# A change to a kernel

A Trainium2 kernel in raw Bass. Each change is traced through the code before it is run; then its result is given, and at the end why.

## The inputs

The reference program's inputs, by name, type and shape:

~~~text
x: float32 [4, 512, 512]
ctx_512: float32 [4, 512, 128]
L0_xattn_q_norm_w: float32 [512]
L0_xattn_k_norm_w: float32 [128]
L0_xattn_w_out: float32 [512, 512]
L0_ffn_W_router: float32 [512, 8]
L0_ffn_W_gate: float32 [512, 1376]
L0_ffn_W_up: float32 [512, 1376]
L0_ffn_W_down: float32 [1376, 512]
L0_ffn_sA_gate: float32 [512, 8]
L0_ffn_sB_gate: float32 [8, 1376]
L0_ffn_sA_up: float32 [512, 8]
L0_ffn_sB_up: float32 [8, 1376]
L0_ffn_sA_down: float32 [1376, 8]
L0_ffn_sB_down: float32 [8, 512]
L0_ffn_A_gate: float32 [8, 512, 8]
L0_ffn_B_gate: float32 [8, 8, 1376]
L0_ffn_A_up: float32 [8, 512, 8]
L0_ffn_B_up: float32 [8, 8, 1376]
L0_ffn_A_down: float32 [8, 1376, 8]
L0_ffn_B_down: float32 [8, 8, 512]
L0_ffn_expert_bias: float32 [8]
L1_xattn_W_k: float32 [128, 128]
L1_xattn_b_k: float32 [128]
L1_xattn_ln_gamma: float32 [512]
L1_xattn_ln_beta: float32 [512]
L1_ffn_router_w: float32 [64, 512]
L1_ffn_w_gate: float32 [64, 512, 192]
L1_ffn_w_up: float32 [64, 512, 192]
L1_ffn_w_down: float32 [64, 192, 512]
~~~

## The kernel

This version passes the check below. Parts that the changes do not touch are left out, as marked.

~~~python
import concourse.bass as bass
from concourse import mybir
F32 = mybir.dt.float32
F32R = mybir.dt.float32r
BF16 = mybir.dt.bfloat16
U32 = mybir.dt.uint32
ALU = mybir.AluOpType
ACT = mybir.ActivationFunctionType
AX = mybir.AxisListType.X
P = 128
B, T, C = 4, 512, 512
NT = T // P
KC = C // P
H, G = 16, 4
HPG = H // G
HD = C // H
CKV = G * HD
ROT = HD // 2
E0, R0 = 8, 8
LR = R0 * (E0 + 1)
# ... lines 21 to 28 stand in the diff
NTOK = B * T
ROWS = NTOK + P
HROW = C + E1
EPS_LN, EPS_RMS, EPS_SIM = 1e-5, 1e-5, 1e-6
class Chain:
    def __init__(self, engine, sem, per, base=0):
        self.engine, self.sem, self.per, self.base, self.n = engine, sem, per, base, 0
    def __call__(self, instruction):
        self.n += 1
        instruction.then_inc(self.sem, 1)
        self.engine.wait_ge(self.sem, self.base + self.n)
    def end(self):
        assert self.n == self.per, (self.sem, self.n, self.per)
def build(nc, x, ctx_in, w, out, hx):
    place = {"at": 16896}
    def sb(name, shape, dt=F32):
        size = 1
        for s in shape[1:]:
            size *= s
        size = -(-size * mybir.dt.size(dt) // 32) * 32
        t = nc.alloc_sbuf_tensor_at(name, shape, dt, offset=place["at"])
        place["at"] += size
        assert place["at"] <= 229344, (name, place["at"])
        return t
    def sem(name):
        return nc.alloc_semaphore(name)
    PS = nc.alloc_psum_tensor("PS", [P, 8 * 512], F32)
    def bank(i, a=0, b=512, parts=P):
        return PS[0:parts, i * 512 + a:i * 512 + b]
    ident = sb("ident", [P, P])
    identb = sb("identb", [P, P], BF16)
    mask_qk = sb("mask_qk", [P, P], BF16)
    mask_kq = sb("mask_kq", [P, P], BF16)
    zrow = sb("zrow", [1, 512], BF16)
# ... lines 63 to 69 stand in the diff
    blockmask = sb("blockmask", [P, NT, P])
    sel = sb("sel", [P, HPG, P], F32R)
    cosw = sb("cosw", [P, NT, C])
    sinw = sb("sinw", [P, NT, C])
# ... lines 74 to 127 left out
    WRAW = [sb(f"WRAW{s}", [P, WCOLS]) for s in range(2)]
    WHI = [sb(f"WHI{s}", [P, WCOLS], F32R) for s in range(2)]
    WLO = [sb(f"WLO{s}", [P, WCOLS], F32R) for s in range(2)]
    SIL = sb("SIL", [P, T])
    HID = sb("HID", [P, T])
# ... lines 133 to 136 left out
    LXH = sb("LXH", [LR, 2, T], F32R)
# ... lines 138 to 172 left out
    names = ("x_loaded ctx_loaded end_sp end_pool end_act end_dve end_pe alone_dve alone_pool alone_pe alone_sp "
             "qab_ready q_ready k_pre norm_in norm_out ctxT_ps ctxT_sb kv_ps kv_act kv_dve "
             "stack_ready stack_T stack_sb_a stack_sb_d v_ready s_ps s_max nm_ready mt_ps rm_ready "
# ... lines 176 to 186 stand in the diff
    scattered = sem("scattered")
    setup_loaded, setup_dve, setup_act, dummy_rows = (sem(n) for n in (
        "setup_loaded", "setup_dve", "setup_act", "dummy_rows"))
    n_loads = [0]
    with nc.Block() as block:
        @block.sync
        def _(sp):
            loads = [(ident, w["ident"]), (identb, w["identb"]), (mask_qk, w["mask_qk"]),
                     (mask_kq, w["mask_kq"]), (iota8, w["iota8"]), (dummy, w["dummy"]),
                     (revt, w["revt"]), (blockmask, w["blockmask"]), (sel_raw, w["sel"]),
                     (cq, w["cos_q"]), (sq, w["sin_q"]), (ck, w["cos_k"]), (sk, w["sin_k"]),
                     (wo_raw, w["wo"]), (ac_raw, w["acat"]), (bd_raw, w["bdown"]),
                     (wk, w["wk"]), (rw, w["rw"])]
            for dst, src in loads:
                n = len(src.shape)
                sp.dma_start(dst[(slice(None),) * n], src).then_inc(setup_loaded, 16)
            sp.dma_start(bk_col[:, :], w["bk"].rearrange("(p a) -> p a", a=1)).then_inc(setup_loaded, 16)
            for dst, src, n in ((bk_row, w["bk"], CKV), (gam, w["gamma"], T), (bet, w["beta"], T),
                                (ebias, w["ebias"], E0), (wq_bc, w["wq"], C), (wkn_bc, w["wkn"], CKV)):
                sp.dma_start(dst[:, :], bcast(src, n)).then_inc(setup_loaded, 16)
            n_loads[0] = len(loads) + 7
            sp.wait_ge(setup_dve, 3)
            sp.dma_start(hx[NTOK:ROWS, :], ZR[:, :]).then_inc(dummy_rows, 16)
            sp.dma_start(out[NTOK:ROWS, :], ZR[:, 0:C]).then_inc(dummy_rows, 16)
            sp.wait_ge(dummy_rows, 32)
        @block.vector
        def _(dve):
            step = Chain(dve, setup_dve, None)
# ... lines 215 to 220 stand in the diff
                                                     (cosk, sink, wkn_bc, ck, sk, G)):
                    def heads(ap, a, b):
                        return ap.rearrange("p (h d) -> p h d", h=nh)[:, :, a:b]
                    def table(ap, a, b):
                        return ap[:, t, a:b].unsqueeze(1).broadcast_to([P, nh, b - a])
                    step(dve.tensor_tensor(heads(tab_c[:, t, :], 0, HD), heads(wt[:, :], 0, HD),
                                           table(c_, 0, HD), ALU.mult))
                    step(dve.tensor_tensor(heads(tab_s[:, t, :], 0, ROT), heads(wt[:, :], ROT, HD),
                                           table(s_, 0, ROT), ALU.mult))
                    step(dve.tensor_tensor(heads(tab_s[:, t, :], ROT, HD), heads(wt[:, :], 0, ROT),
                                           table(s_, ROT, HD), ALU.mult))
            dve.wait_ge(setup_act, 4)
            step(dve.tensor_tensor(woL[:, :, :], wo_raw[:, :, :], woH[:, :, :], ALU.subtract))
            step(dve.tensor_tensor(acL[:, :, :], ac_raw[:, :, :], acH[:, :, :], ALU.subtract))
            step(dve.tensor_tensor(bdL[:, :], bd_raw[:, :], bdH[:, :], ALU.subtract))
        @block.gpsimd
        def _(pool):
            for name in S:
                if name not in BY_DMA:
                    pool.sem_inc(S[name], 1)
            for name in M:
                pool.sem_inc(M[name], 1)
        @block.scalar
        def _(act):
            act.wait_ge(setup_loaded, 16 * n_loads[0])
            for dst, src in ((woH, wo_raw), (acH, ac_raw), (sel, sel_raw)):
                act.activation(dst[:, :, :], src[:, :, :], ACT.Copy).then_inc(setup_act, 1)
            act.activation(bdH[:, :], bd_raw[:, :], ACT.Copy).then_inc(setup_act, 1)
    DVE_B, POOL_B, ACT_B, DVE_G, POOL_G = KSTEPS["dve"], KSTEPS["pool"], KSTEPS["act"], KSTEPS["g_dve"], KSTEPS["g_pool"]
    def batch_start(engine, b):
        for name in ("end_sp", "end_pool", "end_act", "end_dve", "end_pe"):
# ... lines 252 to 257 stand in the diff
            with sp.Fori(0, B) as b:
                batch_start(sp, b)
                alone(sp, "sp")
                sp.dma_start(CTX[:, :, :], rows(ctx_in[bass.ds(b * T, T), :], NT)).then_inc(S["ctx_loaded"], 16)
# ... lines 262 to 269 stand in the diff
                sp.dma_start(WRAW[1][:, :], w["ffn"][P:2 * P, :]).then_inc(w_loaded[1], 16)
                with sp.Fori(1, NF // 2) as i:
                    load_w(2 * i, 0)
                    load_w(2 * i + 1, 1)
                load_w(NF - 1, 0)
                sp.wait_ge(S["key_ready"], 1 + b + 1)
                alone(sp, "sp")
                sp.dma_start(rows(hx[bass.ds(b * T, T), :], NT), HN[:, :, :]).then_inc(S["hx_stored"], 16)
                sp.dma_start(rows(out[bass.ds(b * T, T), :], NT), X[:, :, :]).then_inc(S["out_stored"], 16)
                sp.wait_ge(S["hx_stored"], 16 * (b + 1))
                sp.wait_ge(S["out_stored"], 16 * (b + 1))
                sp.sem_inc(S["end_sp"], 1)
        @block.gpsimd
        def _(pool):
            step = Chain(pool, S["pool_step"], POOL_B)
            with pool.Fori(0, B) as b:
# ... lines 286 to 292 left out
                for t in range(NT):
                    pool.wait_ge(S["qab_ready"], 1 + NT * b + t + 1)
                    pool.tensor_tensor(QR[:, t, :], QA[:, t, :], QB[:, t, :], ALU.add).then_inc(S["q_ready"], 1)
# ... lines 296 to 299 left out
                with pool.Fori(0, G) as g:
# ... lines 301 to 308 left out
                    pool.tensor_tensor(ks[:, :, :, 1, :], kin, ks[:, :, :, 0, :], ALU.subtract).then_inc(S["stack_ready"], 1)
                    for n in range(HPG):
# ... lines 311 to 314 left out
                        pool.tensor_tensor(qs[:, :, 1, :, :], qin, qs[:, :, 0, :, :], ALU.subtract).then_inc(S["stack_ready"], 1)
# ... lines 316 to 319 left out
                    pool.tensor_copy(V5[:, :, 0:HD], CTX[:, :, bass.ds(g * HD, HD)]).then_inc(S["v_ready"], 1)
# ... lines 321 to 323 left out
                def hidden(f, slot):
                    pool.wait_ge(S["hid_ready"], 1 + b * NF + f + 1)
                    pool.wait_ge(S["dn_ps"], 1 + b * NF + f - 1)
                    hid_split(slot)
                def hid_split(slot):
                    alone(pool, "pool")
                    pool.tensor_copy(HH[slot][:, :], HID[:, :]).then_inc(S["hh_ready"], 1)
                def hidden_tail(f, slot):
                    pool.wait_ge(S["hh_ready"], 1 + b * NF + f + 1)
                    pool.tensor_tensor(HL[slot][:, :], HID[:, :], HH[slot][:, :], ALU.subtract).then_inc(S["hl_ready"], 1)
                pool.wait_ge(S["hid_ready"], 1 + b * NF + 1)
                pool.wait_ge(S["dn_ps"], 1 + b * NF)
# ... lines 336 to 348 left out
        def _(act):
            with act.Fori(0, B) as b:
                batch_start(act, b)
                act.wait_ge(S["ctxT_ps"], 1 + b + 1)
                act.activation(XN[:, 0, :], bank(0), ACT.Copy).then_inc(S["ctxT_sb"], 1)
                act.wait_ge(S["kv_ps"], 1 + b + 1)
                act.activation(KVT[:, :], bank(1), ACT.Identity, bias=bk_col[:, 0:1]).then_inc(S["kv_act"], 1)
                with act.Fori(0, G) as g:
                    gi = b * G + g
                    for i, (item, dst) in enumerate(((0, KST), (1, QST[0]), (3, QST[2]))):
                        act.wait_ge(S["stack_T"], 1 + 5 * gi + item + 1)
                        act.activation(dst[:, :], bank(item), ACT.Copy).then_inc(S["stack_sb_a"], 1)
                    for j in range(NT):
                        act.wait_ge(S["st_ps"], 1 + NT * gi + j + 1)
                        n = (NT - j) * P
                        if j == 0:
                            src = PS[:, 4 * 512:8 * 512].rearrange("p (n q) -> p n q", n=HPG)
                        elif j == 1:
                            src = PS[:, 0:4 * 512].rearrange("p (n q) -> p n q", n=HPG)[:, :, 0:n]
                        elif j == 2:
                            src = PS[:, 4 * 512:6 * 512].rearrange("p (n q) -> p n q", n=HPG)
                        else:
                            src = bank(6).rearrange("p (n q) -> p n q", n=HPG)
                        act.activation(PTj(j), src, ACT.Exp).then_inc(S["pt_ready"], 1)
                for t in range(NT):
                    act.wait_ge(S["oT_ps"], 1 + NT * b + t + 1)
                    act.activation(OTH[:, :, t * P:(t + 1) * P], bank(t).rearrange("p (k q) -> p k q", k=KC),
                                   ACT.Copy).then_inc(S["oT_hi"], 1)
                act.wait_ge(S["op_ps"], 1 + NT * (b + 1))
                for t in range(NT):
                    act.wait_ge(S["xT_ps"], 1 + NT * b + t + 1)
                    act.activation(XTH[:, :, t * P:(t + 1) * P], bank(t).rearrange("p (k q) -> p k q", k=KC),
# ... lines 381 to 409 stand in the diff
                    act.wait_ge(S["xT3_ps"], 1 + NT * b + t + 1)
                    act.activation(XTF[:, :, t * P:(t + 1) * P], bank(t).rearrange("p (k q) -> p k q", k=KC),
                                   ACT.Copy).then_inc(S["xT3_sb"], 1)
                act.wait_ge(S["o1_ps"], 1 + b + 1)
                act.activation(OT1[:, :], bank(4), ACT.Copy, scale=float(C) ** -0.5).then_inc(S["o1_sb"], 1)
# ... lines 415 to 418 left out
                for t in range(NT):
                    act.wait_ge(S["xT4_ps"], 1 + NT * b + t + 1)
                    act.activation(XTF[:, :, t * P:(t + 1) * P], bank(4 + t).rearrange("p (k q) -> p k q", k=KC),
                                   ACT.Copy).then_inc(S["xT4_sb"], 1)
# ... lines 423 to 427 left out
        def _(dve):
            step = Chain(dve, S["dve_step"], DVE_B)
            gstep = Chain(dve, S["g_dve"], DVE_G)
            with dve.Fori(0, B) as b:
                step.base, step.n = b * DVE_B, 0
                batch_start(dve, b)
                def sig(instruction, name, value):
                    instruction.then_inc(S[name], 1)
                    dve.wait_ge(S[name], 1 + value)
# ... lines 437 to 452 left out
                dve.wait_ge(S["ctx_loaded"], 16 * (b + 1))
# ... lines 454 to 459 left out
                dve.wait_ge(S["x_loaded"], 16 * (b + 1))
# ... lines 461 to 491 left out
                with dve.Fori(0, G) as g:
# ... lines 493 to 497 left out
                    for i, (t, lo) in enumerate(((3, 0), (2, 4), (1, 0), (0, 2))):
                        dve.wait_ge(S["s_ps"], 1 + NT * gi + i + 1)
                        n = (t + 1) * P
                        if t >= 2:
                            src = PS[:, lo * 512:(lo + 4) * 512].rearrange("p (n k) -> p n k", n=HPG)[:, :, 0:n]
                        else:
                            src = PS[:, lo * 512:lo * 512 + HPG * n].rearrange("p (n k) -> p n k", n=HPG)
# ... lines 505 to 576 left out
                for t in range(NT):
                    ins = dve.tensor_tensor(LG[:, t, :, :], PA[:, t, E0:PJ].rearrange("p (h r) -> p h r", h=2),
                                            WX[:, t, :].unsqueeze(1).broadcast_to([P, 2, LR]), ALU.mult)
                    if t < NT - 1:
# ... lines 581 to 610 stand in the diff
                dve.wait_ge(S["ld_hi"], 1 + b + 1)
                sig(dve.tensor_tensor(LDL[:, :], bank(3, parts=LR), LDH[:, :], ALU.subtract), "ld_lo", b + 1)
                for t in range(NT):
                    dve.wait_ge(S["ffn_ps"], 1 + NT * b + t + 1)
                    sig(dve.tensor_tensor(X[:, t, :], bank(4 + t), X[:, t, :], ALU.add), "x2_ready", NT * b + t + 1)
# ... lines 616 to 652 left out
                sig(dve.tensor_scalar(MK[:, :, :], SR[:, :, :], 0.0, None, ALU.is_lt), "mk_ready", b + 1)
                step(dve.tensor_tensor(SR[:, :, :], MK[:, :, :], SC[:, :, :], ALU.mult))
                step(dve.tensor_reduce(sm[2][:, :], SR[:, :, :], AX, ALU.add))
                step(dve.tensor_scalar(sm[3][:, :], sm[2][:, :], 1e-20, None, ALU.add))
                step(dve.reciprocal(sm[2][:, :], sm[3][:, :]))
# ... lines 658 to 664 stand in the diff
        @block.tensor
        def _(pe):
            def three(dst, a, b_, first, last, **kw):
                pe.matmul(dst, a[0], b_[0], start=first, stop=False, **kw)
                pe.matmul(dst, a[0], b_[1], start=False, stop=False, **kw)
                return pe.matmul(dst, a[1], b_[0], start=False, stop=last, **kw)
            with pe.Fori(0, B) as b:
                batch_start(pe, b)
                pe.wait_ge(S["ctx_loaded"], 16 * (b + 1))
# ... lines 674 to 686 left out
                with pe.Fori(0, G) as g:
# ... lines 688 to 723 left out
                    pe.transpose(bank(3, 0, P), NM2[:, :], ident[:, :]).then_inc(S["mt_ps"], 1)
# ... lines 725 to 764 left out
                for t in range(NT):
# ... lines 766 to 768 left out
                        mm = three(bank(4 + t // 2, (t % 2) * 256, (t % 2) * 256 + PJ),
                                   (XTH[:, k, sl], XTL[:, k, sl]), (acH[:, k, :], acL[:, k, :]), k == 0, k == KC - 1)
                    if t % 2:
# ... lines 772 to 778 stand in the diff
                            c0 = k * 2 * P + h * P
                            three(bank(bk), (hi[:, c0:c0 + P], lo[:, c0:c0 + P]), (XTH[:, k, :], XTL[:, k, :]),
                                  k == 0, False)
                        c0 = WBG + h * P
                        three(bank(bk), (hi[0:LR, c0:c0 + P], lo[0:LR, c0:c0 + P]), (LXH[:, h, :], LXL[:, h, :]),
# ... lines 784 to 789 stand in the diff
                        three(bank(2, t * LR, (t + 1) * LR), (HH[slot][:, sl], HL[slot][:, sl]),
                              (hi[:, WAD:WAD + LR], lo[:, WAD:WAD + LR]), False, False, skip_group_check=True)
                        mm = three(bank(4 + t), (HH[slot][:, sl], HL[slot][:, sl]),
                                   (hi[:, WD:WD + C], lo[:, WD:WD + C]), False, False, skip_group_check=True)
                    mm.then_inc(S["dn_ps"], 1)
                pe.wait_ge(S["lg_ready"], 1 + b + 1)
                for h in range(2):
                    for t in range(NT):
                        mm = pe.transpose(bank(6 + h, t * P, (t + 1) * P, parts=LR), LG[:, t, h, :], ident[:, :])
                    mm.then_inc(S["lx_ps"], 1)
# ... lines 800 to 804 left out
                alone(pe, "pe")
                with pe.Fori(0, NF // 2) as i:
                    for d in (1, 2):
                        gate_up(2 * i + d, d % 2)
# ... lines 809 to 814 stand in the diff
                    mm = three(bank(2, t * LR, (t + 1) * LR), (HH[slot][:, sl], HL[slot][:, sl]),
                               (hi[:, WAD:WAD + LR], lo[:, WAD:WAD + LR]), False, True, skip_group_check=True)
                mm.then_inc(S["ha_ps"], 1)
# ... lines 818 to 821 left out
                mm.then_inc(S["dn_ps"], 1)
# ... lines 823 to 856 left out
                alone(pe, "pe")
                for t in range(NT):
                    mm = pe.transpose(bank(1, t * P, (t + 1) * P, parts=E1), MK[:, t, :], ident[:, :])
                mm.then_inc(S["mk_ps"], 1)
# ... lines 861 to 913 stand in the diff
            def load(e, s):
                sp.dma_start(W1[s][:, :, :], w["w1"][bass.ds(e * P, P), :].rearrange(
                    "p (k f) -> p k f", k=KC)).then_inc(w1_loaded[s], 16)
                sp.dma_start(W2[s][:, :, :], w["w2"][bass.ds(e * FH, FH), :].rearrange(
                    "p (h c) -> p h c", h=2)).then_inc(w2_loaded[s], 16)
            for s in range(NW):
                load(s, s)
            with sp.Fori(1, E1 // NW) as i:
                for s in range(NW):
                    sp.wait_ge(M["y_ps"], 1 + i * NW + s + 1 - NW)
                    alone(sp, "sp")
                    sp.wait_ge(w1_loaded[s], 16 * i)
                    sp.wait_ge(w2_loaded[s], 16 * i)
                    alone(sp, "sp")
# ... lines 928 to 938 stand in the diff
                                        ).then_inc(gathered[s], 16)
            def scatter(e, s, first=False):
                if not first:
                    pool.wait_ge(scattered, 16 * e)
                    alone(pool, "pool")
                pool.sem_inc(M["added"], 1)
# ... lines 945 to 1038 stand in the diff
    c = {}
    c["ident"] = np.eye(P, dtype=np.float32)
    bf = mybir.dt.np(BF16)
    c["identb"] = np.eye(P).astype(bf)
# ... lines 1043 to 1047 left out
    c["revt"] = np.tile(2 * NTOK - np.arange(NTOK, dtype=np.float32), (E1, 1))
# ... lines 1049 to 1112 left out
~~~

## The check

Each version is built for the chip and then run in the instruction-level simulator with its race detector on. The run must end, and the outputs must be finite and agree with the reference within bounds. A version can fail by a data race, a semaphore race, a deadlock, NaN or inf, wrong values, a read of memory that it has not written, or a refusal by the build. The simulator fills memory that was never written with NaN and refuses most reads of bytes that still belong to an earlier tile.

## Change 1, to the kernel above

~~~diff
--- before.py
+++ after.py
@@ -21,8 +21,9 @@
 DFF = 1376
 NF = -(-DFF // P)
 PJ = E0 + 2 * LR
-WG, WU, WD = 0, P, KC * 2 * P
-WBG, WBU, WAD = WD + C, WD + C + P, WD + C + 2 * P
+WBG = KC * 2 * P
+WBU, WD = WBG + P, WBG + 2 * P
+WAD = WD + C
 WCOLS = WAD + LR
 E1, K1, F1, CAP = 64, 8, 192, 128
 FH = F1 // 2
@@ -63,7 +64,9 @@
     iota8 = sb("iota8", [P, E0])
     dummy = sb("dummy", [P, 1])
     revt = sb("revt", [E1, NTOK])
-    KEY = sb("KEY", [E1, NTOK])
+    KEYS = [sb(f"KEYS{i}", [E1, CAP + T]) for i in range(2)]
+    LST = sb("LST", [E1, CAP])
+    next8 = sb("next8", [E1, 8])
     mhalf = sb("mhalf", [P, 8])
     IDX = sb("IDX", [P, E1], U32)
     part3_base = place["at"]
@@ -176,11 +179,11 @@
              "st_ps pt_ready pv_ps o_ready "
              "oT_ps oT_hi oT_lo op_ps x1_ready "
              "xn_ready xT_ps xT_hi xT_lo pj_ps pa_ready sig_ready lg_ready lx_ps lx_hi lx_lo "
-             "w_hi w_lo gate_ps up_ps sil_ready hid_ready hh_ready hl_ready dn_ps ha_ps "
+             "wg_hi wg_lo wd_hi wd_lo gate_ps up_ps sil_ready hid_ready hh_ready hl_ready dn_ps ha_ps "
              "ld_ready ld_ps ld_hi ld_lo ffn_ps x2_ready "
              "xn3_ready xT3_ps xT3_sb o1_ps o1_sb sim_ps y_ready e_ready x3_ready "
              "xn4_ready xT4_ps xT4_sb lgt_ps lgt_max lgt_exp mk_ready mk_ps key_ready "
-             "hx_stored out_stored dve_step pool_step g_dve g_pool").split()
+             "hx_stored out_stored dve_step pool_step g_dve g_pool list_dve").split()
     S = {n: sem(n) for n in names}
     w_loaded = [sem("w_loaded0"), sem("w_loaded1")]
     M = {n: sem("m_" + n) for n in ("idx xgt_ps xgt_sb gu_ps sil wc hm hmt_ps hmt_sb y_ps y_sb added".split())}
@@ -215,6 +218,8 @@
             step(dve.memset(ZR[:, :], 0.0))
             step(dve.memset(zrow[:, :], 0.0))
             step(dve.memset(mhalf[:, :], -0.5))
+            step(dve.memset(LST[:, :], 0.0))
+            step(dve.memset(KEYS[0][:, CAP:CAP + T], 0.0))
             dve.wait_ge(setup_loaded, 16 * n_loads[0])
             for t in range(NT):
                 for tab_c, tab_s, wt, c_, s_, nh in ((cosw, sinw, wq_bc, cq, sq, H),
@@ -252,6 +257,16 @@
             engine.wait_ge(S[name], 1 + b)
     def alone(engine, name):
         engine.sem_inc(S["alone_" + name], 1)
+    def list_round(dve, n, c):
+        step = Chain(dve, S["list_dve"], 6, n * 6)
+        for h in range(2):
+            src, dst = KEYS[h], KEYS[1 - h]
+            alone(dve, "dve")
+            step(dve.max(next8[:, :], src[:, :]))
+            alone(dve, "dve")
+            step(dve.match_replace(dst[:, :], next8[:, :], src[:, :], -1.0))
+            step(dve.tensor_copy(LST[:, bass.ds(16 * c + 8 * h, 8)], next8[:, :]))
+        step.end()
     with nc.Block() as block:
         @block.sync
         def _(sp):
@@ -262,8 +277,10 @@
                 sp.dma_start(XIN[:, :, :], rows(x[bass.ds(b * T, T), :], NT)).then_inc(S["x_loaded"], 16)
                 sp.wait_ge(S["x1_ready"], 1 + NT * (b + 1))
                 def load_w(f, slot):
-                    sp.wait_ge(S["w_hi"], 1 + b * NF + f - 1)
-                    sp.wait_ge(S["w_lo"], 1 + b * NF + f - 1)
+                    sp.wait_ge(S["wg_hi"], 1 + b * NF + f - 1)
+                    sp.wait_ge(S["wg_lo"], 1 + b * NF + f - 1)
+                    sp.wait_ge(S["wd_hi"], 1 + b * NF + f - 1)
+                    sp.wait_ge(S["wd_lo"], 1 + b * NF + f - 1)
                     alone(sp, "sp")
                     sp.dma_start(WRAW[slot][:, :], w["ffn"][bass.ds(f * P, P), :]).then_inc(w_loaded[slot], 16)
                 sp.dma_start(WRAW[0][:, :], w["ffn"][0:P, :]).then_inc(w_loaded[0], 16)
@@ -381,29 +398,34 @@
                                    ACT.Copy).then_inc(S["xT_hi"], 1)
                 act.wait_ge(S["pa_ready"], 1 + b + 1)
                 act.activation(r8[0][:, :, :], PA[:, :, 0:E0], ACT.Exp, scale=-1.0).then_inc(S["sig_ready"], 1)
-                def whi(f, slot, loads):
+                N0, N1 = NF // 2 + 1, NF // 2
+                def wg_hi(f, slot, loads):
                     act.wait_ge(w_loaded[slot], 16 * loads)
-                    act.activation(WHI[slot][:, :], WRAW[slot][:, :], ACT.Copy).then_inc(S["w_hi"], 1)
-                N0, N1 = NF // 2 + 1, NF // 2
-                whi(0, 0, b * N0 + 1)
-                for h in range(2):
-                    act.wait_ge(S["lx_ps"], 1 + 2 * b + h + 1)
-                    act.activation(LXH[:, h, :], bank(6 + h, parts=LR), ACT.Copy).then_inc(S["lx_hi"], 1)
-                whi(1, 1, b * N1 + 1)
+                    act.activation(WHI[slot][:, 0:WD], WRAW[slot][:, 0:WD], ACT.Copy).then_inc(S["wg_hi"], 1)
+                def wd_hi(slot):
+                    act.activation(WHI[slot][:, WD:WCOLS], WRAW[slot][:, WD:WCOLS], ACT.Copy).then_inc(S["wd_hi"], 1)
                 def silu(f):
                     act.wait_ge(S["gate_ps"], 1 + b * NF + f + 1)
                     act.wait_ge(S["hid_ready"], 1 + b * NF + f)
                     act.activation(SIL[:, :], bank(0), ACT.Silu).then_inc(S["sil_ready"], 1)
-                silu(0)
+                def chunk(f, slot, next_loads):
+                    if next_loads is not None:
+                        act.wait_ge(S["up_ps"], 1 + b * NF + f)
+                        wg_hi(f + 1, 1 - slot, next_loads)
+                    if not (isinstance(f, int) and f < 2):
+                        act.wait_ge(S["dn_ps"], 1 + b * NF + f - 1)
+                    wd_hi(slot)
+                    silu(f)
+                wg_hi(0, 0, b * N0 + 1)
+                for h in range(2):
+                    act.wait_ge(S["lx_ps"], 1 + 2 * b + h + 1)
+                    act.activation(LXH[:, h, :], bank(6 + h, parts=LR), ACT.Copy).then_inc(S["lx_hi"], 1)
+                chunk(0, 0, b * N1 + 1)
                 with act.Fori(0, NF // 2 - 1) as i:
                     for d in (1, 2):
-                        act.wait_ge(S["dn_ps"], 1 + b * NF + 2 * i + d)
-                        whi(None, (d + 1) % 2, (b * N0 + i + 2) if d == 1 else (b * N1 + i + 2))
-                        silu(2 * i + d)
-                act.wait_ge(S["dn_ps"], 1 + b * NF + NF - 2)
-                whi(None, 0, (b + 1) * N0)
-                silu(NF - 2)
-                silu(NF - 1)
+                        chunk(2 * i + d, d % 2, (b * N0 + i + 2) if d == 1 else (b * N1 + i + 2))
+                chunk(NF - 2, 1, (b + 1) * N0)
+                chunk(NF - 1, 0, None)
                 act.wait_ge(S["ld_ps"], 1 + b + 1)
                 act.activation(LDH[:, :], bank(3, parts=LR), ACT.Copy).then_inc(S["ld_hi"], 1)
                 for t in range(NT):
@@ -581,30 +603,32 @@
                         step(ins)
                     else:
                         sig(ins, "lg_ready", b + 1)
-                def wlo(n, slot):
-                    dve.wait_ge(S["w_hi"], 1 + b * NF + n + 1)
-                    sig(dve.tensor_tensor(WLO[slot][:, :], WRAW[slot][:, :], WHI[slot][:, :], ALU.subtract),
-                        "w_lo", b * NF + n + 1)
-                def hid(n):
-                    dve.wait_ge(S["sil_ready"], 1 + b * NF + n + 1)
-                    dve.wait_ge(S["up_ps"], 1 + b * NF + n + 1)
-                    dve.wait_ge(S["hl_ready"], 1 + b * NF + n)
-                    sig(dve.tensor_tensor(HID[:, :], SIL[:, :], bank(1), ALU.mult), "hid_ready", b * NF + n + 1)
-                wlo(0, 0)
+                def w_rest(n, slot, a, z, hi, lo):
+                    dve.wait_ge(S[hi], 1 + b * NF + n + 1)
+                    sig(dve.tensor_tensor(WLO[slot][:, a:z], WRAW[slot][:, a:z], WHI[slot][:, a:z], ALU.subtract),
+                        lo, b * NF + n + 1)
+                def chunk(f, slot, last=False):
+                    if not last:
+                        w_rest(f + 1, 1 - slot, 0, WD, "wg_hi", "wg_lo")
+                    w_rest(f, slot, WD, WCOLS, "wd_hi", "wd_lo")
+                    dve.wait_ge(S["sil_ready"], 1 + b * NF + f + 1)
+                    dve.wait_ge(S["up_ps"], 1 + b * NF + f + 1)
+                    dve.wait_ge(S["hl_ready"], 1 + b * NF + f)
+                    sig(dve.tensor_tensor(HID[:, :], SIL[:, :], bank(1), ALU.mult), "hid_ready", b * NF + f + 1)
+                w_rest(0, 0, 0, WD, "wg_hi", "wg_lo")
                 for h in range(2):
                     dve.wait_ge(S["lx_hi"], 1 + 2 * b + h + 1)
                     sig(dve.tensor_tensor(LXL[:, h, :], bank(6 + h, parts=LR), LXH[:, h, :], ALU.subtract),
                         "lx_lo", 2 * b + h + 1)
-                wlo(1, 1)
-                hid(0)
+                step(dve.tensor_copy(KEYS[0][:, 0:CAP], LST[:, :]))
+                chunk(0, 0)
                 alone(dve, "dve")
                 with dve.Fori(0, NF // 2 - 1) as i:
                     for d in (1, 2):
-                        wlo(2 * i + d + 1, (d + 1) % 2)
-                        hid(2 * i + d)
-                wlo(NF - 1, 0)
-                hid(NF - 2)
-                hid(NF - 1)
+                        chunk(2 * i + d, d % 2)
+                        list_round(dve, (NF // 2 - 1) * 2 * b + 2 * i + d - 1, 2 * i + d - 1)
+                chunk(NF - 2, 1)
+                chunk(NF - 1, 0, last=True)
                 dve.wait_ge(S["ha_ps"], 1 + b + 1)
                 sig(dve.tensor_tensor(LG[:, :, 0, :], bank(2, 0, NT * LR).rearrange("p (t r) -> p t r", t=NT),
                                       WX[:, :, :], ALU.mult), "ld_ready", b + 1)
@@ -658,7 +682,7 @@
                 step(dve.tensor_tensor(HN[:, :, C:HROW], SR[:, :, :],
                                        sm[2][:, :].unsqueeze(2).broadcast_to([P, NT, E1]), ALU.mult))
                 dve.wait_ge(S["mk_ps"], 1 + b + 1)
-                sig(dve.tensor_tensor(KEY[:, bass.ds(b * T, T)], bank(1, parts=E1), revt[:, bass.ds(b * T, T)],
+                sig(dve.tensor_tensor(KEYS[0][:, CAP:CAP + T], bank(1, parts=E1), revt[:, bass.ds(b * T, T)],
                                       ALU.mult), "key_ready", b + 1)
                 dve.sem_inc(S["end_dve"], 1)
             step.end()
@@ -772,7 +796,7 @@
                         mm.then_inc(S["pj_ps"], 1)
                 def gate_up(f, slot):
                     hi, lo = WHI[slot], WLO[slot]
-                    pe.wait_ge(S["w_lo"], 1 + b * NF + f + 1)
+                    pe.wait_ge(S["wg_lo"], 1 + b * NF + f + 1)
                     for h, (bk, free, done) in enumerate(((0, "sil_ready", "gate_ps"), (1, "hid_ready", "up_ps"))):
                         pe.wait_ge(S[free], 1 + b * NF + f)
                         for k in range(KC):
@@ -784,6 +808,7 @@
                               False, True).then_inc(S[done], 1)
                 def down(f, slot):
                     hi, lo = WHI[slot], WLO[slot]
+                    pe.wait_ge(S["wd_lo"], 1 + b * NF + f + 1)
                     pe.wait_ge(S["hl_ready"], 1 + b * NF + f + 1)
                     for t in range(NT):
                         sl = slice(t * P, (t + 1) * P)
@@ -809,6 +834,7 @@
                         down(2 * i + d - 1, (d + 1) % 2)
                 slot = (NF - 1) % 2
                 hi, lo = WHI[slot], WLO[slot]
+                pe.wait_ge(S["wd_lo"], 1 + b * NF + NF)
                 pe.wait_ge(S["hl_ready"], 1 + b * NF + NF)
                 for t in range(NT):
                     sl = slice(t * P, (t + 1) * P)
@@ -861,53 +887,33 @@
                 pe.wait_ge(S["key_ready"], 1 + b + 1)
                 pe.sem_inc(S["end_pe"], 1)
     place["at"] = part3_base
-    LST = sb("LST", [E1, CAP])
-    KEY2 = sb("KEY2", [E1, NTOK])
-    next8 = [sb(f"next8_{h}", [E1, 8]) for h in range(2)]
     LT = sb("LT", [P, E1])
     lv = sb("lv", [P, E1])
-    list_step, list_ready, list_ps = sem("list_step"), sem("list_ready"), sem("list_ps")
-    W1 = [sb(f"W1_{s}", [P, KC, 2 * F1]) for s in range(4)]
-    W2 = [sb(f"W2_{s}", [FH, 2, C]) for s in range(4)]
-    with nc.Block() as block:
-        @block.vector
-        def _(dve):
-            with dve.Fori(0, CAP // 16) as i:
-                step = Chain(dve, list_step, 6, i * 6)
-                for h, (src, dst) in enumerate(((KEY, KEY2), (KEY2, KEY))):
-                    step(dve.max(next8[h][:, :], src[:, :]))
-                    alone(dve, "dve")
-                    step(dve.match_replace(dst[:, :], next8[h][:, :], src[:, :], -1.0))
-                    step(dve.tensor_copy(LST[:, bass.ds(i * 16 + 8 * h, 8)], next8[h][:, :]))
-                    alone(dve, "dve")
-                step.end()
-            done = CAP // 16 * 6
-            dve.memset(lv[:, :], 0.0).then_inc(list_ready, 1)
-            dve.wait_ge(list_ps, 1)
-            dve.wait_ge(list_ready, 1)
-            step = Chain(dve, list_step, 5, done)
-            lt = bank(0, 0, E1)
-            step(dve.tensor_scalar(lv[:, :], lt, 0.0, None, ALU.is_gt))
-            step(dve.tensor_scalar(LT[:, :], lt, -1.0, float(2 * NTOK), ALU.mult, ALU.add))
-            step(dve.tensor_scalar(LT[:, :], LT[:, :], dummy[:, 0:1], None, ALU.subtract))
-            step(dve.tensor_tensor(LT[:, :], LT[:, :], lv[:, :], ALU.mult))
-            step(dve.tensor_scalar(IDX[:, :], LT[:, :], dummy[:, 0:1], None, ALU.add))
-        @block.tensor
-        def _(pe):
-            pe.wait_ge(list_ready, 1)
-            pe.transpose(bank(0, 0, E1), LST[:, :], ident[0:E1, 0:E1]).then_inc(list_ps, 1)
-    IDX1 = [sb(f"IDX1_{s}", [P, 1], U32) for s in range(4)]
-    XG = [sb(f"XG{s}", [P, HROW]) for s in range(4)]
+    NW, NX = 8, 8
+    W1 = [sb(f"W1_{s}", [P, KC, 2 * F1]) for s in range(NW)]
+    W2 = [sb(f"W2_{s}", [FH, 2, C]) for s in range(NW)]
+    IDX1 = [sb(f"IDX1_{s}", [P, 1], U32) for s in range(NX)]
+    XG = [sb(f"XG{s}", [P, HROW]) for s in range(NX)]
     XGT = [sb(f"XGT{s}", [P, KC, P]) for s in range(2)]
     WC = [sb(f"WC{s}", [P, 1]) for s in range(2)]
     SL = [sb(f"SL{s}", [P, F1]) for s in range(2)]
     HM = [sb(f"HM{s}", [P, F1]) for s in range(2)]
     HMT = [sb(f"HMT{s}", [FH, 2, P]) for s in range(2)]
-    YE = [sb(f"YE{s}", [P, C]) for s in range(2)]
-    w1_loaded = [sem(f"w1_loaded{s}") for s in range(4)]
-    w2_loaded = [sem(f"w2_loaded{s}") for s in range(4)]
-    gathered = [sem(f"gathered{s}") for s in range(4)]
-    NW = 4
+    YE = [sb(f"YE{s}", [P, C]) for s in range(4)]
+    lst_ready, lst_ps, idx_ready = sem("lst_ready"), sem("lst_ps"), sem("idx_ready")
+    w1_loaded = [sem(f"w1_loaded{s}") for s in range(NW)]
+    w2_loaded = [sem(f"w2_loaded{s}") for s in range(NW)]
+    gathered = [sem(f"gathered{s}") for s in range(NX)]
+    AHEAD = 4
+    def experts(engine, body, start, stop):
+        rounds = (stop - start) // NW
+        def call(i, d):
+            body((i * NW + start + d), (start + d) % NW, i + (start + d) // NW)
+        with engine.Fori(0, rounds) as i:
+            for d in range(NW):
+                call(i, d)
+        for e in range(start + rounds * NW, stop):
+            body(e, e % NW, e // NW)
     with nc.Block() as block:
         @block.sync
         def _(sp):
@@ -928,11 +934,10 @@
                     load(i * NW + s, s)
         @block.gpsimd
         def _(pool):
-            def gather(e, s, ahead):
+            def gather(e, s):
                 alone(pool, "pool")
                 pool.tensor_copy(IDX1[s][:, :], IDX[:, bass.ds(e, 1)]).then_inc(M["idx"], 1)
-            def start_gather(n, s):
-                pool.wait_ge(M["idx"], 1 + n)
+                pool.wait_ge(M["idx"], 1 + e + 1)
                 alone(pool, "pool")
                 pool.indirect_dma_start(out=XG[s][:, :], out_offset=None, in_=hx,
                                         in_offset=bass.IndirectOffsetOnAxis(ap=IDX1[s][:, 0:1], axis=0),
@@ -945,94 +950,140 @@
                 pool.wait_ge(M["y_sb"], 1 + e + 1)
                 alone(pool, "pool")
                 pool.indirect_dma_start(out=out, out_offset=bass.IndirectOffsetOnAxis(ap=IDX1[s][:, 0:1], axis=0),
-                                        in_=YE[s % 2][:, :], in_offset=None, compute_op=ALU.add,
+                                        in_=YE[s % 4][:, :], in_offset=None, compute_op=ALU.add,
                                         ).then_inc(scattered, 16)
-            def expert(e, s, first=False, last=False):
-                if not last:
-                    ahead = (s + 2) % NW
-                    pool.wait_ge(M["hm"], 1 + e)
-                    if not first:
-                        pool.wait_ge(scattered, 16 * e)
-                    gather(e + 2, ahead, None)
-                    start_gather(e + 3, ahead)
-                scatter(e, s, first)
-            for s in range(2):
-                gather(s, s, 0)
-                start_gather(s + 1, s)
-            for s in range(NW):
-                expert(s, s, first=(s == 0))
+            def expert(e, s, r):
+                scatter(e, s)
+                pool.wait_ge(M["hm"], 1 + e + AHEAD - NX + 1)
+                gather(e + AHEAD, (s + AHEAD) % NX)
+            pool.wait_ge(idx_ready, 1)
+            for e in range(AHEAD):
+                gather(e, e)
+            for e in range(AHEAD):
+                scatter(e, e, first=(e == 0))
+                gather(e + AHEAD, e + AHEAD)
             alone(pool, "pool")
-            with pool.Fori(1, E1 // NW - 1) as i:
-                for s in range(NW):
-                    expert(i * NW + s, s)
-            for s in range(NW):
-                expert(E1 - NW + s, s, last=(s >= 2))
+            experts(pool, expert, AHEAD, E1 - AHEAD)
+            for e in range(E1 - AHEAD, E1):
+                scatter(e, e % NX)
             pool.wait_ge(scattered, 16 * E1)
         @block.tensor
         def _(pe):
-            with pe.Fori(0, E1 // NW) as i:
-                for s in range(NW):
-                    e = i * NW + s
-                    u = s % 2
-                    pe.wait_ge(gathered[s], 16 * (i + 1))
-                    pe.wait_ge(M["xgt_sb"], 1 + e)
-                    for k in range(KC):
-                        mm = pe.transpose(bank(u, k * P, (k + 1) * P), XG[s][:, k * P:(k + 1) * P], ident[:, :])
-                    mm.then_inc(M["xgt_ps"], 1)
-                    pe.wait_ge(w1_loaded[s], 16 * (i + 1))
-                    pe.wait_ge(M["xgt_sb"], 1 + e + 1)
-                    pe.wait_ge(M["hm"], 1 + e)
-                    for k in range(KC):
-                        mm = pe.matmul(bank(2 + u, 0, 2 * F1), XGT[u][:, k, :], W1[s][:, k, :], start=(k == 0),
-                                       stop=(k == KC - 1))
-                    mm.then_inc(M["gu_ps"], 1)
-                    pe.wait_ge(M["hm"], 1 + e + 1)
-                    for h in range(2):
-                        mm = pe.transpose(bank(4 + u, h * P, (h + 1) * P, parts=FH), HM[u][:, h * FH:(h + 1) * FH],
-                                          ident[:, :])
-                    mm.then_inc(M["hmt_ps"], 1)
-                    pe.wait_ge(w2_loaded[s], 16 * (i + 1))
-                    pe.wait_ge(M["hmt_sb"], 1 + e + 1)
-                    pe.wait_ge(M["y_sb"], 1 + e)
-                    for h in range(2):
-                        mm = pe.matmul(bank(6 + u), HMT[u][:, h, :], W2[s][:, h, :], start=(h == 0), stop=(h == 1))
-                    mm.then_inc(M["y_ps"], 1)
+            def rows_T(e, s, r):
+                pe.wait_ge(gathered[s], 16 * (r + 1))
+                pe.wait_ge(M["xgt_sb"], 1 + e - 1 if not isinstance(e, int) or e > 1 else 1)
+                for k in range(KC):
+                    mm = pe.transpose(bank(s % 2, k * P, (k + 1) * P), XG[s][:, k * P:(k + 1) * P], ident[:, :])
+                mm.then_inc(M["xgt_ps"], 1)
+            def gate_up(e, s, r):
+                pe.wait_ge(w1_loaded[s], 16 * (r + 1))
+                pe.wait_ge(M["xgt_sb"], 1 + e + 1)
+                pe.wait_ge(M["hm"], 1 + e - 1 if not isinstance(e, int) or e > 1 else 1)
+                for k in range(KC):
+                    mm = pe.matmul(bank(2 + s % 2, 0, 2 * F1), XGT[s % 2][:, k, :], W1[s][:, k, :], start=(k == 0),
+                                   stop=(k == KC - 1))
+                mm.then_inc(M["gu_ps"], 1)
+            def hidden_T(e, s):
+                pe.wait_ge(M["hm"], 1 + e + 1)
+                pe.wait_ge(M["hmt_sb"], 1 + e)
+                for h in range(2):
+                    mm = pe.transpose(bank(4 + s % 2, h * P, (h + 1) * P, parts=FH), HM[s % 2][:, h * FH:(h + 1) * FH],
+                                      ident[:, :])
+                mm.then_inc(M["hmt_ps"], 1)
+            def down(e, s, r):
+                pe.wait_ge(w2_loaded[s], 16 * (r + 1))
+                pe.wait_ge(M["hmt_sb"], 1 + e + 1)
+                pe.wait_ge(M["y_sb"], 1 + e)
+                for h in range(2):
+                    mm = pe.matmul(bank(6 + s % 2), HMT[s % 2][:, h, :], W2[s][:, h, :], start=(h == 0), stop=(h == 1))
+                mm.then_inc(M["y_ps"], 1)
+            pe.wait_ge(lst_ready, 1)
+            pe.transpose(bank(0, 0, E1), LST[:, :], ident[0:E1, 0:E1]).then_inc(lst_ps, 1)
+            pe.wait_ge(idx_ready, 1)
+            rows_T(0, 0, 0)
+            gate_up(0, 0, 0)
+            rows_T(1, 1, 0)
+            def expert(e, s, r):
+                last = isinstance(e, int) and e == E1 - 1
+                gate_up(e, s, r)
+                hidden_T(e - 1, (s - 1) % NW)
+                if not last:
+                    rows_T(e + 1, (s + 1) % NW, r + (s + 1) // NW)
+                down(e - 1, (s - 1) % NW, r if s else r - 1)
+            experts(pe, expert, 1, E1)
+            hidden_T(E1 - 1, NW - 1)
+            down(E1 - 1, NW - 1, E1 // NW - 1)
         @block.scalar
         def _(act):
-            with act.Fori(0, E1 // NW) as i:
-                for s in range(NW):
-                    e = i * NW + s
-                    u = s % 2
-                    act.wait_ge(M["xgt_ps"], 1 + e + 1)
-                    act.wait_ge(M["gu_ps"], 1 + e)
-                    act.activation(XGT[u][:, :, :], bank(u).rearrange("p (k q) -> p k q", k=KC),
-                                   ACT.Copy).then_inc(M["xgt_sb"], 1)
-                    act.wait_ge(M["gu_ps"], 1 + e + 1)
-                    act.wait_ge(M["hm"], 1 + e)
-                    act.activation(SL[u][:, :], bank(2 + u, 0, F1), ACT.Silu).then_inc(M["sil"], 1)
-                    act.wait_ge(M["y_ps"], 1 + e + 1)
-                    act.wait_ge(M["added"], 1 + e)
-                    act.activation(YE[u][:, :], bank(6 + u), ACT.Copy).then_inc(M["y_sb"], 1)
+            def rows_T(e, u):
+                act.wait_ge(M["xgt_ps"], 1 + e + 1)
+                act.wait_ge(M["gu_ps"], 1 + e - 1 if not isinstance(e, int) or e > 1 else 1)
+                act.activation(XGT[u][:, :, :], bank(u).rearrange("p (k q) -> p k q", k=KC),
+                               ACT.Copy).then_inc(M["xgt_sb"], 1)
+            def silu(e, u):
+                act.wait_ge(M["gu_ps"], 1 + e + 1)
+                act.wait_ge(M["hm"], 1 + e - 1 if not isinstance(e, int) or e > 1 else 1)
+                act.activation(SL[u][:, :], bank(2 + u, 0, F1), ACT.Silu).then_inc(M["sil"], 1)
+            def down(e, s):
+                act.wait_ge(M["y_ps"], 1 + e + 1)
+                if not isinstance(e, int) or e > 3:
+                    act.wait_ge(M["added"], 1 + e - 3)
+                act.activation(YE[s % 4][:, :], bank(6 + s % 2), ACT.Copy).then_inc(M["y_sb"], 1)
+            rows_T(0, 0)
+            silu(0, 0)
+            rows_T(1, 1)
+            def expert(e, s, r):
+                silu(e, s % 2)
+                if not (isinstance(e, int) and e == E1 - 1):
+                    rows_T(e + 1, (s + 1) % 2)
+                down(e - 1, (s - 1) % NW)
+            for e in range(1, 5):
+                expert(e, e, 0)
+            experts(act, expert, 5, E1)
+            down(E1 - 1, NW - 1)
         @block.vector
         def _(dve):
-            with dve.Fori(0, E1 // NW) as i:
-                for s in range(NW):
-                    e = i * NW + s
-                    u = s % 2
-                    dve.wait_ge(gathered[s], 16 * (i + 1))
-                    dve.wait_ge(M["hmt_ps"], 1 + e)
-                    dve.tensor_copy(WC[u][:, :], XG[s][:, bass.ds(C + e, 1)]).then_inc(M["wc"], 1)
-                    dve.wait_ge(M["wc"], 1 + e + 1)
-                    dve.wait_ge(M["sil"], 1 + e + 1)
-                    dve.scalar_tensor_tensor(out=HM[u][:, :], in0=SL[u][:, :], scalar=WC[u][:, 0:1],
-                                             in1=bank(2 + u, F1, 2 * F1), op0=ALU.mult,
-                                             op1=ALU.mult).then_inc(M["hm"], 1)
-                    dve.wait_ge(M["hmt_ps"], 1 + e + 1)
-                    dve.wait_ge(M["y_ps"], 1 + e)
-                    dve.tensor_copy(HMT[u][:, :, :], bank(4 + u, 0, 2 * P, parts=FH).rearrange(
-                        "p (h q) -> p h q", h=2)).then_inc(M["hmt_sb"], 1)
-BY_DMA = {"x_loaded", "ctx_loaded", "hx_stored", "out_stored", "dve_step", "g_dve", "g_pool"}
-KSTEPS = {"dve": 152, "pool": 0, "act": 0, "g_dve": 5, "g_pool": 6}
+            dve.tensor_copy(KEYS[0][:, 0:CAP], LST[:, :]).then_inc(lst_ready, 1)
+            dve.wait_ge(lst_ready, 1)
+            done = B * (NF // 2 - 1) * 2
+            alone(dve, "dve")
+            with dve.Fori(0, CAP // 16) as i:
+                list_round(dve, done + i, i)
+            dve.wait_ge(S["list_dve"], 6 * (done + CAP // 16))
+            dve.memset(lv[:, :], 0.0).then_inc(lst_ready, 1)
+            dve.wait_ge(lst_ps, 1)
+            dve.wait_ge(lst_ready, 2)
+            step = Chain(dve, S["list_dve"], 4, 6 * (done + CAP // 16))
+            lt = bank(0, 0, E1)
+            step(dve.tensor_scalar(lv[:, :], lt, 0.0, None, ALU.is_gt))
+            step(dve.tensor_scalar(LT[:, :], lt, -1.0, float(2 * NTOK), ALU.mult, ALU.add))
+            step(dve.tensor_scalar(LT[:, :], LT[:, :], dummy[:, 0:1], None, ALU.subtract))
+            step(dve.tensor_tensor(LT[:, :], LT[:, :], lv[:, :], ALU.mult))
+            dve.tensor_scalar(IDX[:, :], LT[:, :], dummy[:, 0:1], None, ALU.add).then_inc(idx_ready, 1)
+            def gated(e, s, r):
+                u = s % 2
+                dve.wait_ge(M["hm"], 1 + e - 1 if not isinstance(e, int) or e > 1 else 1)
+                dve.tensor_copy(WC[u][:, :], XG[s][:, bass.ds(C + e, 1)]).then_inc(M["wc"], 1)
+                dve.wait_ge(M["wc"], 1 + e + 1)
+                dve.wait_ge(M["sil"], 1 + e + 1)
+                dve.scalar_tensor_tensor(out=HM[u][:, :], in0=SL[u][:, :], scalar=WC[u][:, 0:1],
+                                         in1=bank(2 + u, F1, 2 * F1), op0=ALU.mult,
+                                         op1=ALU.mult).then_inc(M["hm"], 1)
+            def hidden_T(e, u):
+                dve.wait_ge(M["hmt_ps"], 1 + e + 1)
+                dve.wait_ge(M["y_ps"], 1 + e - 1 if not isinstance(e, int) or e > 1 else 1)
+                dve.tensor_copy(HMT[u][:, :, :], bank(4 + u, 0, 2 * P, parts=FH).rearrange(
+                    "p (h q) -> p h q", h=2)).then_inc(M["hmt_sb"], 1)
+            dve.wait_ge(gathered[0], 16)
+            gated(0, 0, 0)
+            def expert(e, s, r):
+                hidden_T(e - 1, (s - 1) % 2)
+                dve.wait_ge(gathered[s], 16 * (r + 1))
+                gated(e, s, r)
+            experts(dve, expert, 1, E1)
+            hidden_T(E1 - 1, 1)
+BY_DMA = {"x_loaded", "ctx_loaded", "hx_stored", "out_stored", "dve_step", "g_dve", "g_pool", "list_dve"}
+KSTEPS = {"dve": 153, "pool": 0, "act": 0, "g_dve": 5, "g_pool": 6}
 def shape_constants():
     import numpy as np
     p = np.arange(P)
~~~

### Trace

1. Hunks in order.
- Layout: `WBG`=1024, `WBU`=1152, `WD`=1280, `WAD`=1792, `WCOLS`=1864.
- `KEY` becomes `KEYS[0..1]` of [64, 640]; `LST` and `next8` move below `part3_base`.
- Semaphores `wg_hi wg_lo wd_hi wd_lo list_dve` are new; `w_hi w_lo` go.
- Setup gains memsets of `LST` and `KEYS[0][:, CAP:]`.
- `list_round` is added.
- `load_w` takes four waits.
- ACT and DVE split the weight conversion into gate and down parts; DVE also runs list rounds.
- The key write goes to `KEYS[0]`.
- PE waits on `wg_lo` and `wd_lo`.
- The separate list block goes and its work joins the expert block. `NW`=`NX`=8, `YE` has 4 slots, and all five engines are rewritten.
- `KSTEPS["dve"]`=153.

2. Layout. `gate_up` reads `c0 = k * 2 * P + h * P` (below 1024) and `WBG + h * P` (1024 to 1279), so all of it lies under `WD`=1280. `down` reads `WD:WD + C` and `WAD:WAD + LR`, 1280 to 1863. The two parts are disjoint. The host packing is left out.

3. Space in part 3. W1 49152, W2 32768, XG 18432, YE 8192, XGT 4096, SL and HM 3072, HMT 2048, LT and lv 512, IDX1 256, WC 64: 118592 bytes. The base is near 34 KB. The limit 229344 is far off.

4. Weight slots. Can `wg_hi(f + 1)` overwrite gate columns still being read? It waits `up_ps` >= 1 + b*11 + f, so gate_up(f-1), the previous user of that slot, has finished. `wd_hi` waits `dn_ps` >= 1 + b*11 + f - 1, so down(f-2) is finished. The WLO writes follow those through `wg_hi` and `wd_hi`. Load counts: slot 0 holds f=0,2,..,10 (`N0`=6) and slot 1 holds 1,..,9 (`N1`=5). At i=0, d=1, f+1=2 waits b*6+2; at i=3, d=2, f+1=9 waits b*5+5; the last is (b+1)*6. All match. WRAW reload of f waits until both parts of f-2 are converted on both engines.

5. Deadlock in this loop? ACT chunk f needs up(f-1) and down(f-2). PE issues gate_up(f-1), down(f-2), gate_up(f), and gate_up(f) needs `wg_lo` f, which DVE gives in chunk f-1. Load f+1 needs the `wd_lo` of f-1, also given in chunk f-1. No cycle appears.

6. List rounds in the batch. 4 trips of 2 give 8 rounds of 16, so 128 columns. n runs over 8b..8b+7 and the Chain bases are 6n, contiguous from 0; `list_dve` is in `BY_DMA`, hence starts at 0. Batch 0 works on the memset zeros: 640 zeros, 128 replaced, list zero. `KEYS[1]` is wholly written by `match_replace` before its read. At the end of each batch `KEYS[0][:, CAP:CAP + T]` takes the new keys, and they are merged one batch later. Batch 3's keys therefore remain for the last block. One extra `step` gives 152 + 1 = 153.

7. The last block, DVE side: `dve.tensor_copy(KEYS[0][:, 0:CAP], LST[:, :]).then_inc(lst_ready, 1)` makes `lst_ready` 1. Then come eight `list_round` calls, each writing `LST[:, bass.ds(16 * c + 8 * h, 8)]` twice. Only after `wait_ge(S["list_dve"], 6 * (done + CAP // 16))`, 240, does `dve.memset(lv[:, :], 0.0).then_inc(lst_ready, 1)` raise it to 2. DVE itself then waits `lst_ready` >= 2.

8. PE side: `pe.wait_ge(lst_ready, 1)` and `pe.transpose(bank(0, 0, E1), LST[:, :], ...)`. Which increment meets the value 1? The first, on the copy into `KEYS[0]`, before any round. Does anything else hold PE? It has no earlier instruction in this block, and no `list_dve` wait is printed on PE. The removed block had one `list_ready` increment, on a memset after all rounds, so its wait for 1 was enough; now two exist. PE reads all 128 columns of `LST` while DVE's sixteen 8-column copies write them with no order between them. That is an unordered read and write of the same SBUF bytes on every schedule.

9. Values in that case: the transpose probably sees the list of batches 0 to 2, lacking batch 3's tokens. Experts with fewer than 128 tokens before batch 3 would lose some. That effect comes after the unordered access.

10. Remaining: PE pipeline. rows_T(e) reuses bank e%2 after `xgt_sb` of e-2. gate_up(e) follows hm(e-2). hidden_T(e) follows the `hmt_sb` of e-1, and down(e) follows the `y_sb` of e-1. `experts(pe, expert, 1, E1)` does 7 rounds, 1 to 56, then 57 to 63; e=8 gives s=0, r=1, and its down takes r-1=0. Correct.

11. Pool: gather(e+4) refills slot (e+4)%8 after hm(e-4) and after scatters up to e-1. IDX1 and XG are both free then. 4 to 59 is 7 full rounds.

12. `YE` with four slots: ACT down(e) waits `added` >= 1 + e - 3. Starting at 1, `added` becomes 2 + e' at scatter step e', when only scatters up to e'-1 are complete. So the wait proves e' = e-4, hence scatters only up to e-5, whereas `YE[e % 4]` is read by scatter e-4. For most e, PE's rows_T(e+2) precedes down(e), and gather(e+2) follows completion of scatters up to e-3, which closes it. For e=63 no such gather exists: the scatters awaited before gather(63) go only up to 58, and scatter 59 reads `YE[3]`. The Trainium skill's DMA page says a later descriptor on one queue of an engine implies earlier reads are finished, so the bytes may be safe there. A second, weaker suspicion of the same kind.

13. Weighing. The weight pipeline and incremental merge hold. The certain fault is in step 8: a stale threshold of 1 on `lst_ready` lets PE read `LST` against DVE's later writes. With the race detector on, this should be reported ahead of any comparison of values; the `YE` case comes later.

Verdict before the run: it fails with a data race (chance of passing: 4 in 100).

### Result

The version failed with a data race.

~~~text
RaceCondition: Single-core race (core 0)
WRITE(LST_59) without proper synchronization with prior op READ(LST_59) which is PE instruction #5537, but this WRITE is only synchronized with PE instructions through #5536.
Prior Instruction I-3489 :  PE Matmult wait:S[lst_ready]>=1 out=[dt.float32@PS_set:[[4096, 128], [1, 64]]] in=[dt.float32@ident_49_set:[[128, 64], [1, 64]], dt.float32@LST_59_set:[[128, 64], [1, 128]]] start_tensor_calc=True stop_tensor_calc=True is_transpose=True tile_size=(64, 128) tile_position=(0, 0)  update:S[lst_ps]++1
Current Instruction I-4083 : DVE TensorCopy out=[dt.float32@LST_59_set:R[DVE_tmp_4088][[128, 64], [1, 8]]] in=[dt.float32@next8_60_set:[[8, 64], [1, 8]]]  update:S[list_dve]++1
~~~

## Trying a fix

Step 8 found it: READ I-3489 is PE's transpose, PE instruction #5537, behind lst_ready>=1; WRITE I-4083 is a list_round copy on DVE, synchronized only through #5536. PE needs threshold 2, raised after every round. Step 12's added threshold is one low too; it becomes 1 + e - 2.

~~~diff
--- before.py
+++ after.py
@@ -998,5 +998,5 @@
                     mm = pe.matmul(bank(6 + s % 2), HMT[s % 2][:, h, :], W2[s][:, h, :], start=(h == 0), stop=(h == 1))
                 mm.then_inc(M["y_ps"], 1)
-            pe.wait_ge(lst_ready, 1)
+            pe.wait_ge(lst_ready, 2)
             pe.transpose(bank(0, 0, E1), LST[:, :], ident[0:E1, 0:E1]).then_inc(lst_ps, 1)
             pe.wait_ge(idx_ready, 1)
@@ -1028,5 +1028,5 @@
                 act.wait_ge(M["y_ps"], 1 + e + 1)
                 if not isinstance(e, int) or e > 3:
-                    act.wait_ge(M["added"], 1 + e - 3)
+                    act.wait_ge(M["added"], 1 + e - 2)
                 act.activation(YE[s % 4][:, :], bank(6 + s % 2), ACT.Copy).then_inc(M["y_sb"], 1)
             rows_T(0, 0)
~~~

The second lst_ready increment follows the wait for all list steps, so PE reads a finished LST, while DVE waits for lst_ps only after issuing that increment. The added threshold now proves that scatter e-4 completed before YE[e % 4] is overwritten; scatter e-3 needs no later YE, so no cycle appears. The counts and the space stay unchanged. A further race in the rewritten expert block, hidden until now, remains the main risk. Chance of passing: 87 in 100.

The patched version passed the check.

The run confirms the `lst_ready` hunk, which cures the fault; the patched version was not run on a chip. No run tested the `added` hunk alone. "threshold is one low too" is false if both DMAs use the same rings: `gather(63)` is issued after scatter 59, so its awaited writes follow that scatter's reads. The hunk then adds more order than needed and gives up the overlap of that scatter with the last `YE` copy.

## Why change 1 failed

A threshold counts increments, whichever instruction makes them; that comes from the code and the message. Before the change, `list_ready` had a single increment, on a memset after all rounds, and this protected the transpose. The new threshold of 2 can be met only by the memset of `lv`, which does not wait for PE.

A chip would be exposed too. The Trainium skill's architecture page states that engines run in parallel and synchronize only through semaphores. `LST` would likely be read without batch 3's tokens, giving wrong indices (not run).

The trace in hindsight. The verdict before the run was right. Step 8 decided it, by asking which increment meets the value 1; its sixteen 8-column copies and the 240 of step 7 recount correctly.
One false phrase: step 1, "all five engines are rewritten". The sync body is unchanged apart from `NW`, so four are rewritten.
Step 12 recounts: the `added` wait for e=63 is met at 61, raised by scatter step 59 before that scatter is issued, with scatters proven complete only up to 58. The semaphore alone leaves the reuse of `YE[3]` open, but the same-ring read order that the step cites covers it where the gather runs on every engine that the scatter used. The patched version raised the threshold, so its pass does not test the old one.
Step 9 on values is likely but not run. Step 2 left the host packing of `w["ffn"]` open; the pass of the patched version settles it for the simulator.

To carry over. When a semaphore gains an earlier increment, recount every wait on it, on each engine, and ask which instruction now meets the old threshold.
